# A change to a kernel

A Trainium2 kernel in raw Bass. Each change is traced through the code before it is run; then its result is given, and at the end why.

## The inputs

From the reference program:

~~~python
kernel_name = 'mk_seq_preln_d1_jaxref_r8_251525'
_drawn_inputs = setup_inputs
def setup_inputs(seed: int=0):
    np.random.seed(seed)
    _w = jnp.asarray
    def _L0_attn_setup():
        import jax, jax.numpy as jnp
        import numpy as np
        B, S, IN_DIM, D_MODEL, NUM_HEADS = (4, 256, 128, 128, 16)
        HEAD_DIM = D_MODEL // NUM_HEADS
        CAUSAL = True
        NEG = -9000000000000000.0
        def _xavier(key, shape):
            fan_out, fan_in = shape
            limit = (6.0 / (fan_in + fan_out)) ** 0.5
            return jax.random.uniform(key, shape, jnp.float32, -limit, limit)
        key = jax.random.key(seed)
        ks = jax.random.split(key, 5)
        x = jax.random.normal(ks[0], (B, S, IN_DIM), jnp.float32)
        Wq = _xavier(ks[1], (D_MODEL, IN_DIM))
        Wk = _xavier(ks[2], (D_MODEL, IN_DIM))
        Wv = _xavier(ks[3], (D_MODEL, IN_DIM))
        Wo = _xavier(ks[4], (D_MODEL, D_MODEL))
        bq = jnp.zeros((D_MODEL,), jnp.float32)
        bk = jnp.zeros((D_MODEL,), jnp.float32)
        bv = jnp.zeros((D_MODEL,), jnp.float32)
        bo = jnp.zeros((D_MODEL,), jnp.float32)
        return {'x': x, 'Wq': Wq, 'bq': bq, 'Wk': Wk, 'bk': bk, 'Wv': Wv, 'bv': bv, 'Wo': Wo, 'bo': bo}
    _L0_attn_in = _L0_attn_setup()
    def _L0_ffn_setup():
        import jax, jax.numpy as jnp
        import numpy as np
        B, S, H, I, E = (2, 512, 128, 64, 8)
        key = jax.random.key(seed)
        ks = jax.random.split(key, 5)
        scale_h = 1.0 / np.sqrt(H)
        scale_i = 1.0 / np.sqrt(I)
        return {'hidden_states': jax.random.normal(ks[0], (B, S, H), dtype=jnp.float32), 'gate_w': jax.random.normal(ks[1], (E, H), dtype=jnp.float32) * scale_h, 'w_gate': jax.random.normal(ks[2], (E, I, H), dtype=jnp.float32) * scale_h, 'w_up': jax.random.normal(ks[3], (E, I, H), dtype=jnp.float32) * scale_h, 'w_down': jax.random.normal(ks[4], (E, H, I), dtype=jnp.float32) * scale_i}
    _L0_ffn_in = _L0_ffn_setup()
    _d = {'L0_attn_x': _L0_attn_in['x'], 'L0_attn_Wq': _L0_attn_in['Wq'], 'L0_attn_bq': _L0_attn_in['bq'], 'L0_attn_Wk': _L0_attn_in['Wk'], 'L0_attn_bk': _L0_attn_in['bk'], 'L0_attn_Wv': _L0_attn_in['Wv'], 'L0_attn_bv': _L0_attn_in['bv'], 'L0_attn_Wo': _L0_attn_in['Wo'], 'L0_attn_bo': _L0_attn_in['bo'], 'L0_ffn_gate_w': _L0_ffn_in['gate_w'], 'L0_ffn_w_gate': _L0_ffn_in['w_gate'], 'L0_ffn_w_up': _L0_ffn_in['w_up'], 'L0_ffn_w_down': _L0_ffn_in['w_down']}
    _x0 = _d['L0_attn_x']
    _d['L0_attn_x'] = jax.random.normal(jax.random.fold_in(jax.random.key(seed), 1), (4, 1024, 128), dtype=_x0.dtype)
    del _x0
    return _d
def setup_inputs(seed=0):
    import zlib
    import numpy as np
    out = dict(_drawn_inputs(seed))
    spreads = {'L0_attn_bq': (0.0, 0.1),
     'L0_attn_bk': (0.0, 0.1),
     'L0_attn_bv': (0.0, 0.1),
     'L0_attn_bo': (0.0, 0.1)}
    factors = {}
    for name, (base, spread) in spreads.items():
        noise = np.random.default_rng([zlib.crc32(name.encode()), seed]).standard_normal(out[name].shape)
        drawn = base * np.exp(spread * noise) if base else spread * noise
        out[name] = jnp.asarray(drawn.astype(out[name].dtype))
    for name, factor in factors.items():
        out[name] = (out[name] * factor).astype(out[name].dtype)
    return out
~~~

## The kernel

This version passes the check below.

~~~python
import concourse.bass as bass
from concourse import mybir
from contextlib import ExitStack
FP32 = mybir.dt.float32
BF16 = mybir.dt.bfloat16
ALU = mybir.AluOpType
ACT = mybir.ActivationFunctionType
AX = mybir.AxisListType
P = 128
BATCH, SEQ, DIM = 4, 1024, 128
HEADS, HD = 16, 8
EXPERTS, INNER = 8, 64
PAIRS = EXPERTS // 2
HALF = 512
TPH = HALF // P
TILES = BATCH * SEQ // P
STEPS = BATCH * SEQ // HALF
GH = 4
UNITS = BATCH * HEADS // GH
UPB = UNITS // BATCH
PART_ROWS = ((0, 3), (3, 2), (5, 1))
ROWS = 6 * HD
ROWS_M = ROWS + 3
INV_COLS = HEADS * SEQ // P
EPS = 1e-5
SCALE = float(HD) ** -0.5
MASKED = -1e30
LOWEST = -3e38
SLOTS = [(c, j, max(0, P * j - HALF * c), HALF - max(0, P * j - HALF * c))
         for c in range(2) for j in range(TPH * (c + 1))]
DIAG = [i for i, (c, j, _, _) in enumerate(SLOTS) if j >= TPH * c]
LAST = {c: max(i for i, s in enumerate(SLOTS) if s[0] == c) for c in range(2)}
LOADS = [(i, rg, s, 1) for i, sl in enumerate(SLOTS) if sl[3] > HALF // 2 for s in range(2) for rg in range(2)]
LOADS += [(i, rg, 0, 2) for i, sl in enumerate(SLOTS) if sl[3] <= HALF // 2 for rg in range(2)]
LOADS.sort(key=lambda l: (l[0], l[2], l[1]))
NL = len(LOADS)
SLOT_LOADS = [[n for n, l in enumerate(LOADS) if l[0] == i] for i in range(len(SLOTS))]
PIECES = []
PIECES.append((P, 0, [(qt, s, P * qt, True) for qt in (0, 4) for s in range(2)]))
PIECES.append((2 * P, 0, [(1, s, 0, True) for s in range(2)]))
PIECES.append((P, 0, [(qt, s, P * qt, True) for qt in (2, 6) for s in range(2)]))
PIECES.append((2 * P, 1, [(2, s, 0, False) for s in range(2)]))
PIECES += [(HALF, 0, [(3, s, 0, True)]) for s in range(2)]
NC0 = len(PIECES)
PIECES.append((2 * P, 0, [(5, s, HALF, True) for s in range(2)]))
PIECES.append((2 * P, 1, [(6, s, HALF, False) for s in range(2)]))
PIECES += [(HALF, 0, [(7, s, HALF, True)]) for s in range(2)]
PIECES += [(HALF, 2, [(qt, s, 0, False)]) for qt in range(4, 8) for s in range(2)]
NP = len(PIECES)
ORDER = "PSPSSVSSPSVSSaVPSSSPVPSSSPSVSPSSVSPSSVPSSPVSSPVbSSSPVPSSPSVSPSSSSPSPSVSS"
LATE = 3
NB = 4
def unit_order(u):
    out = []
    seen = {"S": 0, "V": 0, "P": 0}
    for letter in ORDER:
        n = seen.get(letter, 0)
        seen[letter] = n + 1
        if letter == "S":
            out.append(("load", u, n))
        elif letter == "V":
            if n >= LATE:
                out.append(("values", u, n - LATE))
            elif u:
                out.append(("values", u - 1, len(SLOTS) - LATE + n))
        elif letter == "a":
            out.append(("turn", u, 1))
        elif u + 1 < UNITS:
            out.append(("piece", u + 1, n) if letter == "P" else ("turn", u + 1, 0))
    assert seen["S"] == NL and seen["V"] == len(SLOTS) and seen["P"] == NP
    if u == UNITS - 1:
        out += [("values", u, len(SLOTS) - LATE + n) for n in range(LATE)]
    return out
LEAD = [("piece", 0, n) for n in range(NP)]
LEAD.insert(NC0 + 3, ("turn", 0, 0))
ORDERS = [unit_order(u) for u in range(UNITS)]
USES = [e for e in LEAD + [e for o in ORDERS for e in o] if e[0] in ("piece", "turn")]
USE = {e: r for r, e in enumerate(USES)}
def slot_at(u, i):
    return u * len(SLOTS) + i
def load_at(u, n):
    return u * NL + n
def slot_loaded(u, i):
    return load_at(u, SLOT_LOADS[i][-1]) + 1
def diag_at(u, i):
    return u * len(DIAG) + DIAG.index(i) + 1
def layer_kernel(nc, x, wq_t, wk_t, wv_t, wo_t, bq, bk, bv, bo, gate_t, wg_t, wu_t, wd_t, out):
    split = nc.dram_tensor("split_parts", (2, 3, UNITS, HD, GH * SEQ), BF16, kind="Internal").ap()
    inverse = nc.dram_tensor("inverse_sums", (UNITS * GH, SEQ), FP32, kind="Internal").ap()
    sums = nc.dram_tensor("value_sums", (UNITS, GH, HD + 1, SEQ), FP32, kind="Internal").ap()
    x_tiles = x.rearrange("b (n p) f -> p (b n) f", p=P)
    out_tiles = out.rearrange("b (n p) f -> p (b n) f", p=P)
    ctx = ExitStack()
    with ctx:
        def sb(name, shape, dt=FP32):
            return ctx.enter_context(nc.sbuf_tensor(name, shape, dt))
        def sem(name):
            return ctx.enter_context(nc.semaphore(name))
        w_qkv = sb("w_qkv", [P, 3, DIM])
        w_o = sb("w_o", [P, DIM])
        w_gate = sb("w_gate", [P, EXPERTS])
        w_g = sb("w_g", [P, EXPERTS * INNER])
        w_u = sb("w_u", [P, EXPERTS * INNER])
        w_d = sb("w_d", [P, PAIRS, DIM])
        b_qk = sb("b_qk", [P, 2])
        b_v = sb("b_v", [P, 1])
        b_o = sb("b_o", [P, DIM])
        ident = sb("ident", [P, P])
        ident_b = sb("ident_b", [P, P], BF16)
        pick = sb("pick", [P, 2, P], BF16)
        shade = sb("shade", [P, 2, P], BF16)
        shut = sb("shut", [EXPERTS, EXPERTS * INNER], BF16)
        ramp = sb("ramp", [P, TPH, EXPERTS])
        minus_half = sb("minus_half", [P, TPH])
        x_sb = sb("x_sb", [P, TILES, DIM])
        v_all = sb("v_all", [P, BATCH, SEQ // P, UPB * GH, HD + 1])
        stats = sb("stats", [P, 2, TPH, 6])
        moments = sb("moments", [P, 2, TPH, 2])
        spread = sb("spread", [P, 2, TPH])
        rstd = sb("rstd", [P, 2, TPH])
        xn = sb("xn", [P, 2, TPH, DIM])
        xn_t = sb("xn_t", [P, 2, HALF])
        qk = sb("qk", [P, 2, 2, HALF])
        rest = sb("rest", [P, 2, 2, HALF])
        part = sb("part", [P, 2, 2, 3, HALF], BF16)
        q_rows = sb("q_rows", [P, 3, 2, SEQ], BF16)
        k_rows = sb("k_rows", [P, 3, 2, SEQ], BF16)
        prob = sb("prob", [P, NB, GH, HALF])
        top_p = sb("top_p", [P, 3, SEQ // P, GH])
        top = sb("top", [P, 2, TPH, GH])
        top_rest = sb("top_rest", [P, 2, TPH, GH])
        top_part = sb("top_part", [P, 2, TPH, 2, 3, 2], BF16)
        top_rows = sb("top_rows", [12, 2, HALF], BF16)
        sum_sb = sb("sum_sb", [P, 2, HALF])
        numer, denom = qk[:, 0, :, :], qk[:, 1, :, :]
        attn = rest[:, 0, :, :]
        inv = sb("inv", [P, BATCH, INV_COLS])
        best = sb("best", [P, 2, TPH])
        hit = sb("hit", [P, 2, TPH, EXPERTS])
        first = sb("first", [P, 2, TPH])
        refused = sb("refused", [P, 2, TPH, EXPERTS], BF16)
        refused_t = sb("refused_t", [EXPERTS, HALF], BF16)
        weight = sb("weight", [P, 2, TPH])
        xs = sb("xs", [P, 2, TPH, DIM])
        xs_t = sb("xs_t", [P, 2, HALF])
        hidden, silu = prob[:, 0, :, :], prob[:, 1, 0:2, :]
        y = sb("y", [P, 2, TPH, DIM])
        ps = ctx.enter_context(nc.psum_tensor("ps", [P, 8, HALF], FP32))
        BANK_V = 3
        BANK_PROJ, BANK_TURN, BANK_ROUTE, BANK_GATE, BANK_UP, BANK_DOWN = 5, 6, 7, (0, 1), (2, 4), 3
        def pair_banks(r):
            return slice(4 + 2 * (r % 2), 6 + 2 * (r % 2))
        def pair_of(name):
            return [sem(name + "_0"), sem(name + "_1")]
        weights_in = sem("weights_in")
        bias_in = sem("bias_in")
        bv_wide_set = sem("bv_wide_set")
        bias_mm = sem("bias_mm")
        bias_set = sem("bias_set")
        qkv_in = sem("qkv_in")
        x_in = [sem(f"x_in_{n}") for n in range(STEPS)]
        k_rows_set = sem("k_rows_set")
        const_set = sem("const_set")
        v_ones_set = sem("v_ones_set")
        top_low_set = sem("top_low_set")
        bank_v_set = sem("bank_v_set")
        moments_set = pair_of("moments_set")
        rstd_set = pair_of("rstd_set")
        xn_set = pair_of("xn_set")
        turned = pair_of("turned")
        xn_t_set = pair_of("xn_t_set")
        qk_mm = pair_of("qk_mm")
        v_mm = pair_of("v_mm")
        qk_set = pair_of("qk_set")
        part2_set = pair_of("part2_set")
        part3_set = pair_of("part3_set")
        v_set = pair_of("v_set")
        split_out = pair_of("split_out")
        dve_chain = sem("dve_chain")
        pool_chain = sem("pool_chain")
        rows_in = [sem(f"rows_in_{k}") for k in range(3)]
        top_in = [[sem(f"top_in_{k}_{c}") for c in range(2)] for k in range(3)]
        load_mm = sem("load_mm")
        exp_done = sem("exp_done")
        diag_done = sem("diag_done")
        values_mm = sem("values_mm")
        sum_set = sem("sum_set")
        sum_out = pair_of("sum_out")
        use_mm = sem("use_mm")
        use_free = sem("use_free")
        top_set = sem("top_set")
        top_part_set = sem("top_part_set")
        bo_added = sem("bo_added")
        attn_in = pair_of("attn_in")
        sums_in = sem("sums_in")
        inv_set = sem("inv_set")
        inv_out = sem("inv_out")
        attn_set = sem("attn_set")
        proj_mm = sem("proj_mm")
        moments3 = sem("moments3")
        rstd3 = sem("rstd3")
        xn3 = sem("xn3")
        xn_turned = sem("xn_turned")
        xn_t3 = sem("xn_t3")
        logit_mm = sem("logit_mm")
        best_set = sem("best_set")
        tanh_set = sem("tanh_set")
        refused_set = sem("refused_set")
        refused_turned = sem("refused_turned")
        refused_t_set = sem("refused_t_set")
        xs_set = sem("xs_set")
        xs_turned = sem("xs_turned")
        xs_t_set = sem("xs_t_set")
        gate_mm = sem("gate_mm")
        up_mm = sem("up_mm")
        silu_set = sem("silu_set")
        hidden_set = sem("hidden_set")
        down_mm = sem("down_mm")
        y_set = sem("y_set")
        y_out = pair_of("y_out")
        def hold(eng, s, value):
            if value > 0:
                eng.wait_ge(s, value)
        class Chain:
            def __init__(self, eng, s):
                self.eng, self.s, self.n = eng, s, 0
            def link(self, ins):
                self.n += 1
                ins.then_inc(self.s, 1)
                self.eng.wait_ge(self.s, self.n)
        FRONT = (4, 7, 8)
        block = ctx.enter_context(nc.Block())
        @block.sync
        def _(sp):
            def load_x(n):
                sp.dma_start(x_sb[:, n * TPH:(n + 1) * TPH, :],
                             x_tiles[:, n * TPH:(n + 1) * TPH, :]).then_inc(x_in[n], 16)
            load_x(0)
            for dst, src in ((w_qkv[:, 0, :], wq_t), (w_qkv[:, 1, :], wk_t), (w_qkv[:, 2, :], wv_t),
                             (b_qk[:, 0:1], bq), (b_qk[:, 1:2], bk)):
                sp.dma_start(dst, src).then_inc(qkv_in, 16)
            for dst, src in ((b_v[:], bv), (w_o[:], wo_t), (b_o[:], bo.to_broadcast((P, DIM)))):
                sp.dma_start(dst, src).then_inc(bias_in, 16)
            for n in range(1, STEPS):
                load_x(n)
            def send_parts(b, h):
                sp.wait_ge(part3_set[h], b + 1)
                sp.dma_start(split[:, :, b * UPB:(b + 1) * UPB, :, :]
                             .rearrange("s n u d (g t) -> (u d g) (s n) t", g=GH)
                             [:, :, h * HALF:(h + 1) * HALF],
                             part[:, h, :, :, :].rearrange("p s n t -> p (s n) t")
                             ).then_inc(split_out[h], 16)
            def load_rows(u):
                k = u % 3
                for rg in range(2):
                    heads = slice(2 * rg * SEQ, (2 * rg + 2) * SEQ)
                    for first_row, n in PART_ROWS:
                        q_part = {3: 0, 2: 1, 1: 2}[n]
                        rows = slice(64 * rg + first_row * HD, 64 * rg + (first_row + n) * HD)
                        sp.dma_start(q_rows[rows, k, :, :].rearrange("p s t -> p (s t)"),
                                     split[0, q_part:q_part + 1, u, :, heads].to_broadcast((n, HD, 2 * SEQ))
                                     ).then_inc(rows_in[k], 16)
                        sp.dma_start(k_rows[rows, k, :, :].rearrange("p s t -> p (s t)"),
                                     split[1, 0:n, u, :, heads]).then_inc(rows_in[k], 16)
            def send_top(u, c):
                k = u % 3
                sp.wait_ge(use_free, USE["turn", u, c] + 1)
                for rg in range(2):
                    sp.dma_start(q_rows[64 * rg + ROWS:64 * rg + ROWS_M, k, :, c * HALF:(c + 1) * HALF],
                                 top_rows[6 * rg:6 * rg + 6, c, :]).then_inc(top_in[k][c], 16)
            def send_sums(u, c):
                sp.wait_ge(sum_set, 2 * u + c + 1)
                for g in range(GH):
                    sp.dma_start(sums[u, g, :, c * HALF:(c + 1) * HALF],
                                 sum_sb[32 * g:32 * g + HD + 1, c, :]).then_inc(sum_out[c], 16)
            for b in range(BATCH - 1):
                for h in range(2):
                    send_parts(b, h)
            for h in range(2):
                sp.wait_ge(split_out[h], 16)
            sp.wait_ge(k_rows_set, 1)
            load_rows(0)
            for h in range(2):
                send_parts(BATCH - 1, h)
            load_rows(1)
            for dst, src in ((w_gate[:], gate_t), (w_g[:], wg_t), (w_u[:], wu_t),
                             (w_d[:], wd_t.rearrange("(q r) f -> r q f", q=PAIRS))):
                sp.dma_start(dst, src).then_inc(weights_in, 16)
            for h in range(2):
                sp.wait_ge(split_out[h], 16 * BATCH)
            send_top(0, 0)
            def step(u, between=None):
                send_top(u, 1)
                if between:
                    between()
                if u + 2 < UNITS:
                    hold(sp, load_mm, load_at(u, 0))
                    load_rows(u + 2)
                send_sums(u, 0)
                if u + 1 < UNITS:
                    send_top(u + 1, 0)
                send_sums(u, 1)
            def load_sums(b):
                sp.dma_start(inv[:, b, :], sums[b * UPB:(b + 1) * UPB, :, HD, :]
                             .rearrange("u g (c t) -> (u g) c t", t=INV_COLS)).then_inc(sums_in, 16)
            def store_inverse(b):
                sp.dma_start(inverse[b * HEADS:(b + 1) * HEADS, :]
                             .rearrange("h (c t) -> h c t", t=INV_COLS), inv[:, b, :]).then_inc(inv_out, 16)
            def load_attn(b, h):
                tokens = slice(h * HALF, (h + 1) * HALF)
                sp.dma_start(numer[:, h, :], sums[b * UPB:(b + 1) * UPB, :, 0:HD, tokens]
                             .rearrange("u g d t -> (u g) d t")).then_inc(attn_in[h], 16)
                sp.dma_start(denom[:, h, :], inverse[b * HEADS:(b + 1) * HEADS, None, tokens]
                             .to_broadcast((HEADS, HD, HALF))).then_inc(attn_in[h], 16)
            def first_attn():
                sp.wait_ge(inv_out, 16)
                load_attn(0, 0)
                load_attn(0, 1)
                for b in range(1, BATCH - 1):
                    store_inverse(b)
            for u in range(UNITS - 1):
                step(u)
                if u == UNITS - 3:
                    for c in range(2):
                        sp.wait_ge(sum_out[c], 64 * UPB * (BATCH - 1))
                    for b in range(BATCH - 1):
                        load_sums(b)
            sp.wait_ge(inv_set, 1)
            store_inverse(0)
            step(UNITS - 1, first_attn)
            for c in range(2):
                sp.wait_ge(sum_out[c], 64 * UNITS)
            load_sums(BATCH - 1)
            def store(b, h):
                sp.wait_ge(y_set, b * 2 + h + 1)
                sp.dma_start(out_tiles[:, b * (2 * TPH) + h * TPH:b * (2 * TPH) + (h + 1) * TPH, :],
                             y[:, h, :, :]).then_inc(y_out[h], 16)
            def reload(b):
                for h in range(2):
                    sp.wait_ge(attn_set, b * 2 + h + 1)
                    load_attn(b + 1, h)
                    store(b, h)
            sp.wait_ge(inv_out, 16 * (BATCH - 1))
            reload(0)
            sp.wait_ge(inv_set, 2)
            store_inverse(BATCH - 1)
            sp.wait_ge(inv_out, 16 * BATCH)
            for b in range(1, BATCH - 1):
                reload(b)
            for h in range(2):
                store(BATCH - 1, h)
            for h in range(2):
                sp.wait_ge(y_out[h], 16 * BATCH)
        @block.gpsimd
        def _(pool):
            chain = Chain(pool, pool_chain)
            g = nc.gpsimd
            chain.link(g.memset(ident[:], 0.0))
            chain.link(g.affine_select(out=ident[:], in_=ident[:], pattern=[[-1, P]], base=0,
                                       channel_multiplier=1, compare_op=ALU.not_equal, fill=1.0))
            g.tensor_copy(ident_b[:], ident[:]).then_inc(const_set, 1)
            g.memset(minus_half[:], -0.5).then_inc(const_set, 1)
            for e in range(EXPERTS):
                last = g.memset(ramp[:, :, e:e + 1], float(EXPERTS - e))
            last.then_inc(const_set, 1)
            chain.link(g.memset(shut[:], MASKED))
            chain.link(g.affine_select(out=shut[:], in_=shut[:], pattern=[[1, EXPERTS * INNER]], base=0,
                                       channel_multiplier=-INNER, compare_op=ALU.is_ge, fill=0.0))
            g.affine_select(out=shut[:], in_=shut[:], pattern=[[-1, EXPERTS * INNER]], base=INNER - 1,
                            channel_multiplier=INNER, compare_op=ALU.is_ge, fill=0.0).then_inc(const_set, 1)
            def rsqrt(h, dst_sem):
                chain.link(g.tensor_scalar(spread[:, h, :], moments[:, h, :, 1], EPS, None, ALU.add))
                g.tensor_tensor(rstd[:, h, :], spread[:, h, :], minus_half[:], ALU.pow).then_inc(dst_sem, 1)
            pool.wait_ge(const_set, 4)
            def rsqrt1(b, h):
                pool.wait_ge(moments_set[h], b + 1)
                rsqrt(h, rstd_set[h])
            def third(b, h):
                pool.wait_ge(part2_set[h], b + 1)
                g.tensor_tensor(part[:, h, :, 2, :], rest[:, h, :, :], part[:, h, :, 1, :],
                                ALU.subtract).then_inc(part3_set[h], 1)
            rsqrt1(0, 0)
            rsqrt1(0, 1)
            rsqrt1(1, 0)
            g.memset(k_rows[:], -1.0).then_inc(k_rows_set, 1)
            chain.link(g.memset(pick[:], 0.0))
            chain.link(g.memset(shade[:], 0.0))
            for rg in range(2):
                rows = slice(64 * rg, 64 * rg + 64)
                for e in range(2):
                    chain.link(g.affine_select(out=pick[rows, e, :], in_=pick[rows, e, :], pattern=[[-1, P]],
                                               base=64 * e, channel_multiplier=1, compare_op=ALU.not_equal,
                                               fill=1.0))
                    chain.link(g.affine_select(out=shade[rows, e, :], in_=shade[rows, e, :], pattern=[[-1, P]],
                                               base=64 * e, channel_multiplier=1, compare_op=ALU.is_ge,
                                               fill=MASKED))
            g.memset(v_all[:, :, :, :, HD:HD + 1], 1.0).then_inc(v_ones_set, 1)
            for b in range(BATCH - 1):
                rsqrt1(b + 1, 1)
                third(b, 0)
                if b + 2 < BATCH:
                    rsqrt1(b + 2, 0)
                third(b, 1)
            third(BATCH - 1, 0)
            third(BATCH - 1, 1)
            def split_top(u, c):
                pool.wait_ge(top_set, 2 * u + c + 1)
                if u:
                    pool.wait_ge(use_mm, USE["turn", u - 1, c] + 1)
                src = top[:, c].rearrange("p i (r s) -> p i r s", r=2)
                rest_of = top_rest[:, c].rearrange("p i (r s) -> p i r s", r=2)
                parts = top_part[:, c]
                chain.link(g.tensor_copy(parts[:, :, :, 0, :], src))
                chain.link(g.tensor_tensor(rest_of, src, parts[:, :, :, 0, :], ALU.subtract))
                chain.link(g.tensor_copy(parts[:, :, :, 1, :], rest_of))
                g.tensor_tensor(parts[:, :, :, 2, :], rest_of, parts[:, :, :, 1, :],
                                ALU.subtract).then_inc(top_part_set, 1)
            split_top(0, 0)
            def add_bo(i):
                for j in range(TPH):
                    last = g.tensor_tensor(x_sb[:, i * TPH + j, :], x_sb[:, i * TPH + j, :], b_o[:], ALU.add)
                last.then_inc(bo_added, 1)
            pool.wait_ge(bias_set, 1)
            for i in range(STEPS):
                add_bo(i)
            split_top(0, 1)
            def step(u, between=None):
                for i in range(len(SLOTS)):
                    if between:
                        between(i)
                    if i in DIAG:
                        pool.wait_ge(exp_done, slot_loaded(u, i))
                        blockv = prob[:, i % NB, :, 0:P]
                        g.affine_select(out=blockv, in_=blockv, pattern=[[0, GH], [1, P]], base=0,
                                        channel_multiplier=-1, compare_op=ALU.is_ge,
                                        fill=0.0).then_inc(diag_done, 1)
                    if i == 3 and u + 1 < UNITS:
                        split_top(u + 1, 0)
                if u + 1 < UNITS:
                    split_top(u + 1, 1)
            def weigh(b, h):
                pool.wait_ge(attn_in[h], b * 32 + 32)
                g.tensor_tensor(attn[:, h, :], numer[:, h, :], denom[:, h, :], ALU.mult).then_inc(attn_set, 1)
            def rsqrt3(n, h):
                pool.wait_ge(moments3, n)
                rsqrt(h, rstd3)
            def lead_in(i):
                if i == FRONT[0]:
                    weigh(0, 0)
                    weigh(0, 1)
                    rsqrt3(1, 0)
            for u in range(UNITS - 1):
                step(u)
            step(UNITS - 1, lead_in)
            rsqrt3(2, 1)
            for b in range(BATCH - 1):
                for h in range(2):
                    weigh(b + 1, h)
                    rsqrt3(b * 2 + h + 3, h)
        @block.scalar
        def _(act):
            a = nc.scalar
            act.wait_ge(qkv_in, 16 * 5)
            def copy_xn(b, h):
                act.wait_ge(turned[h], b + 1)
                hold(act, v_mm[h], b)
                a.activation(xn_t[:, h, :], ps[:, 4 * h, :], ACT.Copy).then_inc(xn_t_set[h], 1)
            def copy_qkv(b, h):
                act.wait_ge(qk_mm[h], b + 1)
                hold(act, part2_set[h], b)
                for side in range(2):
                    a.activation(qk[:, h, side, :], ps[:, 4 * h + 1 + side, :], ACT.Identity,
                                 bias=b_qk[:, side:side + 1])
                hold(act, split_out[h], b * 16)
                for side in range(2):
                    last = a.activation(part[:, h, side, 0, :], ps[:, 4 * h + 1 + side, :], ACT.Identity,
                                        bias=b_qk[:, side:side + 1])
                last.then_inc(qk_set[h], 1)
                act.wait_ge(v_mm[h], b + 1)
                a.activation(v_all[:, b, h * TPH:(h + 1) * TPH, :, 0:HD],
                             ps[:, 4 * h + 3, :].rearrange("p (j g d) -> p j g d", j=TPH, d=HD),
                             ACT.Copy).then_inc(v_set[h], 1)
            copy_xn(0, 0)
            for b in range(BATCH - 1):
                copy_xn(b, 1)
                copy_qkv(b, 0)
                copy_xn(b + 1, 0)
                copy_qkv(b, 1)
            copy_xn(BATCH - 1, 1)
            copy_qkv(BATCH - 1, 0)
            copy_qkv(BATCH - 1, 1)
            def take_sums(u, c):
                act.wait_ge(values_mm, slot_at(u, LAST[c]) + 1)
                hold(act, sum_out[c], 64 * u)
                a.activation(sum_sb[:, c, :], ps[:, BANK_V, :], ACT.Copy).then_inc(sum_set, 1)
            def step(u, between=None):
                for n, (i, rg, s, heads) in enumerate(LOADS):
                    cols = SLOTS[i][3]
                    act.wait_ge(load_mm, load_at(u, n) + 1)
                    if n == SLOT_LOADS[i][0]:
                        hold(act, values_mm, slot_at(u, i) - NB + 1)
                    g0 = 2 * rg + s
                    a.activation(prob[:, i % NB, g0:g0 + heads, 0:cols],
                                 ps[:, load_at(u, n) % 3, 0:heads * cols].rearrange("p (s t) -> p s t", s=heads),
                                 ACT.Exp, scale=SCALE).then_inc(exp_done, 1)
                    if n == SLOT_LOADS[i][-1]:
                        if i == 1 and u:
                            take_sums(u - 1, 1)
                        if i == LAST[0] + 2:
                            take_sums(u, 0)
                        if between:
                            between(i)
            for u in range(UNITS - 1):
                step(u)
            def copy_xn3(n, h):
                act.wait_ge(xn_turned, n)
                a.activation(xn_t[:, h, :], ps[:, BANK_TURN, :], ACT.Copy).then_inc(xn_t3, 1)
            def tanh(n, h):
                act.wait_ge(best_set, n)
                a.activation(weight[:, h, :], best[:, h, :], ACT.Tanh, scale=0.5).then_inc(tanh_set, 1)
            def copy_refused(n):
                act.wait_ge(refused_turned, n)
                a.activation(refused_t[:], ps[0:EXPERTS, BANK_ROUTE, :].bitcast(BF16)[:, HALF:],
                             ACT.Copy).then_inc(refused_t_set, 1)
            def copy_xs(n, h):
                act.wait_ge(xs_turned, n)
                a.activation(xs_t[:, h, :], ps[:, BANK_TURN, :], ACT.Copy).then_inc(xs_t_set, 1)
            def lead_in(i):
                if i == FRONT[1] + 1:
                    copy_xn3(1, 0)
                if i == FRONT[2] + 1:
                    tanh(1, 0)
            step(UNITS - 1, lead_in)
            take_sums(UNITS - 1, 1)
            def back(n4, pr):
                act.wait_ge(gate_mm, n4 + pr + 1)
                hold(act, hidden_set, n4 + pr - 1)
                a.activation(silu[:, pr % 2, :], ps[:, BANK_GATE[pr % 2], :], ACT.Silu).then_inc(silu_set, 1)
            copy_refused(1)
            copy_xs(1, 0)
            for n in range(1, STEPS + 1):
                n4, h = 4 * (n - 1), (n - 1) % 2
                more = n < STEPS
                back(n4, 0)
                if more:
                    copy_xn3(n + 1, 1 - h)
                back(n4, 1)
                if more:
                    tanh(n + 1, 1 - h)
                back(n4, 2)
                back(n4, 3)
                if more:
                    copy_refused(n + 1)
                    copy_xs(n + 1, 1 - h)
        @block.vector
        def _(dve):
            chain = Chain(dve, dve_chain)
            v = nc.vector
            def count_moments(src, h, done):
                for i in range(TPH):
                    last = v.bn_stats(stats[:, h, i, :], src(i))
                chain.link(last)
                for i in range(TPH):
                    last = v.bn_aggr(moments[:, h, i, :], stats[:, h, i, :])
                last.then_inc(done, 1)
            def normalise(src, h, done):
                for i in range(TPH):
                    last = v.tensor_scalar(xn[:, h, i, :], src(i), moments[:, h, i, 0:1], rstd[:, h, i:i + 1],
                                           ALU.subtract, ALU.mult)
                last.then_inc(done, 1)
            def x_of(b, h):
                return lambda i: x_sb[:, b * (2 * TPH) + h * TPH + i, :]
            def measure(b, h):
                dve.wait_ge(x_in[2 * b + h], 16)
                count_moments(x_of(b, h), h, moments_set[h])
            def scale(b, h):
                hold(dve, turned[h], b)
                dve.wait_ge(rstd_set[h], b + 1)
                normalise(x_of(b, h), h, xn_set[h])
            def take_parts(b, h):
                hold(dve, split_out[h], b * 16)
                hold(dve, part3_set[h], b)
                dve.wait_ge(qk_set[h], b + 1)
                chain.link(v.tensor_tensor(rest[:, h, :, :], qk[:, h, :, :], part[:, h, :, 0, :],
                                           ALU.subtract))
                v.tensor_copy(part[:, h, :, 1, :], rest[:, h, :, :]).then_inc(part2_set[h], 1)
            v.memset(top_p[:], LOWEST).then_inc(top_low_set, 1)
            measure(0, 0)
            measure(0, 1)
            scale(0, 0)
            dve.wait_ge(bias_in, 16 * 3)
            v.tensor_copy(xs[:, 0, 0, :], b_v[:].to_broadcast((P, DIM))).then_inc(bv_wide_set, 1)
            measure(1, 0)
            dve.wait_ge(bias_mm, 1)
            v.tensor_tensor(b_o[:], b_o[:], ps[:, 7, 0:DIM], ALU.add).then_inc(bias_set, 1)
            scale(0, 1)
            for b in range(BATCH - 1):
                measure(b + 1, 1)
                scale(b + 1, 0)
                take_parts(b, 0)
                if b + 2 < BATCH:
                    measure(b + 2, 0)
                scale(b + 1, 1)
                take_parts(b, 1)
            take_parts(BATCH - 1, 0)
            take_parts(BATCH - 1, 1)
            dve.wait_ge(v_set[0], BATCH)
            v.memset(ps[:, BANK_V, :], 0.0).then_inc(bank_v_set, 1)
            dve.wait_ge(top_low_set, 1)
            def piece(n, r):
                width, place, blocks = PIECES[n]
                banks = ps[:, pair_banks(r), :]
                if width == P:
                    qts = slice(blocks[0][0], blocks[2][0] + 1, blocks[2][0] - blocks[0][0])
                    return v.tensor_reduce(
                        top_p[:, place, qts, :].rearrange("p x (r s) -> p r x s", r=2),
                        banks.rearrange("p r (x s t) -> p r x s t", x=2, s=2), AX.X, ALU.max)
                qt, s = blocks[0][0], blocks[0][1]
                if width == 2 * P:
                    return v.tensor_reduce(top_p[:, place, qt, :],
                                           banks.rearrange("p r (s t) -> p (r s) t", s=2), AX.X, ALU.max)
                return v.tensor_reduce(top_p[:, place, qt, s:s + 3:2], banks, AX.X, ALU.max)
            def turn(c, r):
                src = ps[0:12, pair_banks(r).start, :].bitcast(BF16)[:, 0:HALF]
                return v.tensor_copy(top_rows[:, c, :], src)
            def join(u, c):
                if u:
                    dve.wait_ge(top_part_set, 2 * (u - 1) + c + 1)
                v.tensor_reduce(top[:, c].rearrange("p i g -> p (i g)"),
                                top_p[:, 0:2 + c, c * TPH:(c + 1) * TPH, :].rearrange("p r i g -> p (i g) r"),
                                AX.X, ALU.max).then_inc(top_set, 1)
            def take(e):
                kind, u, n = e
                r = USE[e]
                if kind == "turn" and u:
                    dve.wait_ge(top_in[(u - 1) % 3][n], 32 * ((u - 1) // 3 + 1))
                if kind == "piece" and n in (0, NC0) and u:
                    dve.wait_ge(top_set, 2 * (u - 1) + 2)
                dve.wait_ge(use_mm, r + 1)
                ins = piece(n, r) if kind == "piece" else turn(n, r)
                ins.then_inc(use_free, 1)
                if kind == "piece" and n in (NC0 - 1, NP - 1):
                    dve.wait_ge(use_free, r + 1)
                    join(u, 0 if n == NC0 - 1 else 1)
            def invert(b0, b1):
                v.reciprocal(inv[:, b0:b1], inv[:, b0:b1]).then_inc(inv_set, 1)
            for e in LEAD:
                take(e)
            for u in range(UNITS):
                if u == UNITS - 1:
                    dve.wait_ge(sums_in, 16 * (BATCH - 1))
                    invert(0, BATCH - 1)
                for e in ORDERS[u]:
                    if e[0] in ("piece", "turn"):
                        take(e)
            def x1_of(b, h):
                return x_sb[:, b * (2 * TPH) + h * TPH:b * (2 * TPH) + (h + 1) * TPH, :]
            def residual(n, b, h):
                dve.wait_ge(bo_added, n)
                dve.wait_ge(proj_mm, n)
                chain.link(v.tensor_tensor(x1_of(b, h), ps[:, BANK_PROJ, :].rearrange("p (n f) -> p n f", n=TPH),
                                           x1_of(b, h), ALU.add))
                count_moments(x_of(b, h), h, moments3)
                dve.wait_ge(rstd3, n)
                normalise(x_of(b, h), h, xn3)
            def route(n, h):
                dve.wait_ge(logit_mm, n)
                logits = ps[:, BANK_ROUTE, 0:TPH * EXPERTS].rearrange("p (n e) -> p n e", n=TPH)
                v.tensor_reduce(best[:, h, :], logits, AX.X, ALU.max).then_inc(best_set, 1)
                dve.wait_ge(best_set, n)
                chain.link(v.tensor_tensor(hit[:, h], logits,
                                           best[:, h, :, None].to_broadcast((P, TPH, EXPERTS)), ALU.is_equal))
                chain.link(v.tensor_tensor(hit[:, h], hit[:, h], ramp[:], ALU.mult))
                chain.link(v.tensor_reduce(first[:, h, :], hit[:, h], AX.X, ALU.max))
                v.tensor_tensor(refused[:, h], hit[:, h],
                                first[:, h, :, None].to_broadcast((P, TPH, EXPERTS)),
                                ALU.not_equal).then_inc(refused_set, 1)
                dve.wait_ge(tanh_set, n)
                chain.link(v.tensor_scalar(weight[:, h, :], weight[:, h, :], 0.5, 0.5, ALU.mult, ALU.add))
                for i in range(TPH):
                    last = v.tensor_scalar(xs[:, h, i, :], xn[:, h, i, :], weight[:, h, i:i + 1], None, ALU.mult)
                last.then_inc(xs_set, 1)
            def back(n4, pr):
                dve.wait_ge(up_mm, n4 + pr + 1)
                dve.wait_ge(silu_set, n4 + pr + 1)
                v.tensor_tensor(hidden[:, pr, :], ps[:, BANK_UP[pr % 2], :], silu[:, pr % 2, :],
                                ALU.mult).then_inc(hidden_set, 1)
            def finish(n, b, h):
                dve.wait_ge(down_mm, n)
                hold(dve, y_out[h], b * 16)
                v.tensor_tensor(y[:, h, :, :], ps[:, BANK_DOWN, :].rearrange("p (n f) -> p n f", n=TPH),
                                x1_of(b, h), ALU.add).then_inc(y_set, 1)
            residual(1, 0, 0)
            route(1, 0)
            residual(2, 0, 1)
            for n in range(1, STEPS + 1):
                b, h = divmod(n - 1, 2)
                n4 = 4 * (n - 1)
                if n == 3:
                    dve.wait_ge(sums_in, 16 * BATCH)
                    invert(BATCH - 1, BATCH)
                back(n4, 0)
                back(n4, 1)
                if n < STEPS:
                    route(n + 1, 1 - h)
                back(n4, 2)
                back(n4, 3)
                if n + 2 <= STEPS:
                    residual(n + 2, b + 1, h)
                finish(n, b, h)
        @block.tensor
        def _(pe):
            mm = nc.tensor.matmul
            pe.wait_ge(const_set, 4)
            pe.wait_ge(qkv_in, 16 * 5)
            def turn_tiles(src, bank):
                for i in range(TPH):
                    last = nc.tensor.transpose(ps[:, bank, i * P:(i + 1) * P], src[:, i, :], ident[:])
                return last
            def turn1(b, h):
                pe.wait_ge(xn_set[h], b + 1)
                hold(pe, xn_t_set[h], b)
                turn_tiles(xn[:, h], 4 * h).then_inc(turned[h], 1)
            def project_qk(b, h):
                pe.wait_ge(xn_t_set[h], b + 1)
                hold(pe, qk_set[h], b)
                for side in range(2):
                    last = mm(ps[:, 4 * h + 1 + side, :], w_qkv[:, side, :], xn_t[:, h, :], start=True, stop=True)
                last.then_inc(qk_mm[h], 1)
            def project_v(b, h):
                hold(pe, v_set[h], b)
                for i in range(TPH):
                    last = mm(ps[:, 4 * h + 3, i * P:(i + 1) * P], xn_t[:, h, i * P:(i + 1) * P],
                              w_qkv[:, 2, :], start=True, stop=True)
                last.then_inc(v_mm[h], 1)
            turn1(0, 0)
            pe.wait_ge(bv_wide_set, 1)
            mm(ps[:, 7, 0:DIM], xs[:, 0, 0, :], w_o[:], start=True, stop=True).then_inc(bias_mm, 1)
            pe.wait_ge(bias_set, 1)
            for b in range(BATCH):
                project_qk(b, 0)
                turn1(b, 1)
                project_v(b, 0)
                project_qk(b, 1)
                if b + 1 < BATCH:
                    turn1(b + 1, 0)
                project_v(b, 1)
            for h in range(2):
                pe.wait_ge(qk_set[h], BATCH)
                pe.wait_ge(v_set[h], BATCH)
            def piece(u, n, r):
                width, _, blocks = PIECES[n]
                k = u % 3
                first_bank = pair_banks(r).start
                masked = [blk[3] for blk in blocks]
                for m, (qt, s, k0, _) in enumerate(blocks):
                    for rg in range(2):
                        rows = slice(64 * rg, 64 * rg + ROWS)
                        last = mm(ps[:, first_bank + rg, m * width:(m + 1) * width],
                                  q_rows[rows, k, s, qt * P:(qt + 1) * P],
                                  k_rows[rows, k, s, k0:k0 + width],
                                  start=(m == 0), stop=not masked[0], skip_group_check=True)
                if masked[0]:
                    for e in range(2):
                        for rg in range(2):
                            rows = slice(64 * rg, 64 * rg + 64)
                            dst = (ps[:, first_bank + rg, :].rearrange("p (m t) -> p m t", t=width)
                                   [:, :, width - P + 64 * e:width])
                            last = mm(dst, pick[rows, e, :],
                                      shade[rows, e, None, 64 * e:P].to_broadcast((64, len(blocks), P - 64 * e)),
                                      start=False, stop=True, skip_group_check=True)
                return last
            def turn(c, r):
                bank_b = ps[0:12, pair_banks(r).start, :].bitcast(BF16)
                for i in range(TPH):
                    last = nc.tensor.transpose(bank_b[:, i * P:(i + 1) * P],
                                               top_part[:, c, i].rearrange("p r n s -> p (r n s)"), ident_b[:])
                return last
            def use(e):
                kind, u, n = e
                r = USE[e]
                if kind == "turn":
                    pe.wait_ge(top_part_set, 2 * u + n + 1)
                elif n == 0:
                    pe.wait_ge(rows_in[u % 3], 192 * (u // 3 + 1))
                hold(pe, use_free, r - 1)
                ins = piece(u, n, r) if kind == "piece" else turn(n, r)
                ins.then_inc(use_mm, 1)
            def load(u, n):
                i, rg, s, heads = LOADS[n]
                c, j, q0, cols = SLOTS[i]
                k = u % 3
                l = load_at(u, n)
                if n == SLOT_LOADS[i][0] and j == 0:
                    pe.wait_ge(top_in[k][c], 32 * (u // 3 + 1))
                hold(pe, exp_done, l - 2)
                rows = slice(64 * rg, 64 * rg + ROWS_M)
                for m in range(heads):
                    last = mm(ps[:, l % 3, m * cols:(m + 1) * cols],
                              k_rows[rows, k, s + m, j * P:(j + 1) * P],
                              q_rows[rows, k, s + m, c * HALF + q0:(c + 1) * HALF],
                              start=True, stop=True)
                last.then_inc(load_mm, 1)
            def values(u, i):
                c, j, q0, n = SLOTS[i]
                b, first_head = u // UPB, (u % UPB) * GH
                if j == 0:
                    hold(pe, sum_set, 2 * u + c)
                if i in DIAG:
                    pe.wait_ge(diag_done, diag_at(u, i))
                else:
                    pe.wait_ge(exp_done, slot_loaded(u, i))
                for g in range(GH):
                    last = mm(ps[32 * g:32 * g + HD + 1, BANK_V, q0:HALF], v_all[:, b, j, first_head + g, :],
                              prob[:, i % NB, g, 0:n], start=(j == 0), stop=(i == LAST[c]))
                last.then_inc(values_mm, 1)
            pe.wait_ge(v_ones_set, 1)
            pe.wait_ge(bank_v_set, 1)
            for e in LEAD:
                use(e)
            def project3(n, h):
                pe.wait_ge(attn_set, n)
                for i in range(TPH):
                    last = mm(ps[:, BANK_PROJ, i * P:(i + 1) * P], attn[:, h, i * P:(i + 1) * P], w_o[:],
                              start=True, stop=True)
                last.then_inc(proj_mm, 1)
            def turn_xn(n, h):
                pe.wait_ge(xn3, n)
                turn_tiles(xn[:, h], BANK_TURN).then_inc(xn_turned, 1)
            def logits(n, h):
                pe.wait_ge(xn_t3, n)
                for i in range(TPH):
                    last = mm(ps[:, BANK_ROUTE, i * EXPERTS:(i + 1) * EXPERTS], xn_t[:, h, i * P:(i + 1) * P],
                              w_gate[:], start=True, stop=True)
                last.then_inc(logit_mm, 1)
            def turn_refused(n, h):
                pe.wait_ge(refused_set, n)
                turned_rows = ps[0:EXPERTS, BANK_ROUTE, :].bitcast(BF16)[:, HALF:]
                for i in range(TPH):
                    last = nc.tensor.transpose(turned_rows[:, i * P:(i + 1) * P], refused[:, h, i, :], ident_b[:])
                last.then_inc(refused_turned, 1)
            def turn_xs(n, h):
                pe.wait_ge(xs_set, n)
                turn_tiles(xs[:, h], BANK_TURN).then_inc(xs_turned, 1)
            def back(n, n4, h, pr):
                if pr == 0:
                    pe.wait_ge(xs_t_set, n)
                    pe.wait_ge(refused_t_set, n)
                cols = slice(pr * P, (pr + 1) * P)
                hold(pe, silu_set, n4 + pr - 1)
                gate = ps[:, BANK_GATE[pr % 2], :]
                mm(gate, w_g[:, cols], xs_t[:, h, :], start=True, stop=False)
                mm(gate, shut[:, cols], refused_t[:], start=False, stop=True).then_inc(gate_mm, 1)
                hold(pe, hidden_set, n4 + pr - 1)
                mm(ps[:, BANK_UP[pr % 2], :], w_u[:, cols], xs_t[:, h, :], start=True, stop=True
                   ).then_inc(up_mm, 1)
            def down(n, n4):
                pe.wait_ge(hidden_set, n4 + PAIRS)
                hold(pe, y_set, n - 1)
                for i in range(TPH):
                    for pr in range(PAIRS):
                        last = mm(ps[:, BANK_DOWN, i * P:(i + 1) * P], hidden[:, pr, i * P:(i + 1) * P],
                                  w_d[:, pr, :], start=(pr == 0), stop=(pr == PAIRS - 1))
                last.then_inc(down_mm, 1)
            def lead_in(i):
                if i == FRONT[0]:
                    pe.wait_ge(use_free, len(USES))
                    pe.wait_ge(weights_in, 16 * 4)
                    project3(1, 0)
                if i == FRONT[1]:
                    turn_xn(1, 0)
                if i == FRONT[2]:
                    logits(1, 0)
                    project3(2, 1)
            for u in range(UNITS):
                for e in ORDERS[u]:
                    if e[0] == "load":
                        load(u, e[2])
                    elif e[0] == "values":
                        values(e[1], e[2])
                        if e[1] == UNITS - 1:
                            lead_in(e[2])
                    else:
                        use(e)
            turn_refused(1, 0)
            turn_xs(1, 0)
            pe.wait_ge(exp_done, load_at(UNITS, 0))
            pe.wait_ge(sum_set, 2 * UNITS)
            for n in range(1, STEPS + 1):
                n4, h = 4 * (n - 1), (n - 1) % 2
                more = n < STEPS
                back(n, n4, h, 0)
                if more:
                    turn_xn(n + 1, 1 - h)
                back(n, n4, h, 1)
                if more:
                    logits(n + 1, 1 - h)
                back(n, n4, h, 2)
                back(n, n4, h, 3)
                if n + 2 <= STEPS:
                    project3(n + 2, h)
                if more:
                    turn_refused(n + 1, 1 - h)
                    turn_xs(n + 1, 1 - h)
                down(n, n4)
def kernel(L0_attn_x, L0_attn_Wq, L0_attn_bq, L0_attn_Wk, L0_attn_bk, L0_attn_Wv, L0_attn_bv, L0_attn_Wo,
           L0_attn_bo, L0_ffn_gate_w, L0_ffn_w_gate, L0_ffn_w_up, L0_ffn_w_down):
    import numpy as np
    import concourse.bacc as bacc
    from concourse.bass_utils import run_bass_kernel_spmd
    def t(w):
        return np.ascontiguousarray(np.asarray(w).T)
    def by_unit(w):
        return np.ascontiguousarray(w.reshape(-1, HEADS // GH, GH, HD).transpose(0, 1, 3, 2)).reshape(-1, DIM)
    rows = EXPERTS * INNER
    given = {
        "x": np.asarray(L0_attn_x),
        "wq_t": by_unit(t(L0_attn_Wq)), "wk_t": by_unit(t(L0_attn_Wk)), "wv_t": t(L0_attn_Wv), "wo_t": t(L0_attn_Wo),
        "bq": by_unit(np.asarray(L0_attn_bq)).reshape(DIM, 1), "bk": by_unit(np.asarray(L0_attn_bk)).reshape(DIM, 1),
        "bv": np.asarray(L0_attn_bv).reshape(DIM, 1), "bo": np.asarray(L0_attn_bo).reshape(1, DIM),
        "gate_t": t(L0_ffn_gate_w),
        "wg_t": t(np.asarray(L0_ffn_w_gate).reshape(rows, DIM)),
        "wu_t": t(np.asarray(L0_ffn_w_up).reshape(rows, DIM)),
        "wd_t": np.ascontiguousarray(np.asarray(L0_ffn_w_down).transpose(0, 2, 1)).reshape(rows, DIM),
    }
    nc = bacc.Bacc("TRN2", target_bir_lowering=False, num_devices=1)
    args = [nc.dram_tensor(n, a.shape, FP32, kind="ExternalInput").ap() for n, a in given.items()]
    out = nc.dram_tensor("out", (BATCH, SEQ, DIM), FP32, kind="ExternalOutput").ap()
    layer_kernel(nc, *args, out)
    r = run_bass_kernel_spmd(nc, [given], core_ids=[0])
    return r.results[0]["out"]
~~~

## The check

Each version is built for the chip and then run in the instruction-level simulator with its race detector on. The run must end, and the outputs must be finite and agree with the reference within bounds. A version can fail by a data race, a semaphore race, a deadlock, NaN or inf, wrong values, a read of memory that it has not written, or a refusal by the build. The simulator fills memory that was never written with NaN and refuses most reads of bytes that still belong to an earlier tile.

## Change 1, to the kernel above

~~~diff
--- before.py
+++ after.py
@@ -47,9 +47,9 @@
 PIECES += [(HALF, 0, [(7, s, HALF, True)]) for s in range(2)]
 PIECES += [(HALF, 2, [(qt, s, 0, False)]) for qt in range(4, 8) for s in range(2)]
 NP = len(PIECES)
-ORDER = "PSPSSVSSPSVSSaVPSSSPVPSSSPSVSPSSVSPSSVPSSPVSSPVbSSSPVPSSPSVSPSSSSPSPSVSS"
+ORDER = "PSSSPSPSSVPSSVVaSSSPPVVSSSPSSPSSPSSSPSSPSVVPSSSPVVPSSPSVSPSSSbSPSPSSVVSS"
 LATE = 3
-NB = 4
+NB = 5
 def unit_order(u):
     out = []
     seen = {"S": 0, "V": 0, "P": 0}
@@ -430,11 +430,11 @@
                         between(i)
                     if i in DIAG:
                         pool.wait_ge(exp_done, slot_loaded(u, i))
-                        blockv = prob[:, i % NB, :, 0:P]
+                        blockv = prob[:, slot_at(u, i) % NB, :, 0:P]
                         g.affine_select(out=blockv, in_=blockv, pattern=[[0, GH], [1, P]], base=0,
                                         channel_multiplier=-1, compare_op=ALU.is_ge,
                                         fill=0.0).then_inc(diag_done, 1)
-                    if i == 3 and u + 1 < UNITS:
+                    if i == 4 and u + 1 < UNITS:
                         split_top(u + 1, 0)
                 if u + 1 < UNITS:
                     split_top(u + 1, 1)
@@ -500,13 +500,13 @@
                     if n == SLOT_LOADS[i][0]:
                         hold(act, values_mm, slot_at(u, i) - NB + 1)
                     g0 = 2 * rg + s
-                    a.activation(prob[:, i % NB, g0:g0 + heads, 0:cols],
+                    a.activation(prob[:, slot_at(u, i) % NB, g0:g0 + heads, 0:cols],
                                  ps[:, load_at(u, n) % 3, 0:heads * cols].rearrange("p (s t) -> p s t", s=heads),
                                  ACT.Exp, scale=SCALE).then_inc(exp_done, 1)
                     if n == SLOT_LOADS[i][-1]:
                         if i == 1 and u:
                             take_sums(u - 1, 1)
-                        if i == LAST[0] + 2:
+                        if i == LAST[0] + 3:
                             take_sums(u, 0)
                         if between:
                             between(i)
@@ -526,9 +526,9 @@
                 act.wait_ge(xs_turned, n)
                 a.activation(xs_t[:, h, :], ps[:, BANK_TURN, :], ACT.Copy).then_inc(xs_t_set, 1)
             def lead_in(i):
-                if i == FRONT[1] + 1:
+                if i == FRONT[1] + 3:
                     copy_xn3(1, 0)
-                if i == FRONT[2] + 1:
+                if i == FRONT[2] + 3:
                     tanh(1, 0)
             step(UNITS - 1, lead_in)
             take_sums(UNITS - 1, 1)
@@ -812,7 +812,7 @@
                     pe.wait_ge(exp_done, slot_loaded(u, i))
                 for g in range(GH):
                     last = mm(ps[32 * g:32 * g + HD + 1, BANK_V, q0:HALF], v_all[:, b, j, first_head + g, :],
-                              prob[:, i % NB, g, 0:n], start=(j == 0), stop=(i == LAST[c]))
+                              prob[:, slot_at(u, i) % NB, g, 0:n], start=(j == 0), stop=(i == LAST[c]))
                 last.then_inc(values_mm, 1)
             pe.wait_ge(v_ones_set, 1)
             pe.wait_ge(bank_v_set, 1)
~~~

### Trace

1. The hunks, in order.
   - `ORDER` is rewritten. It touches the issue order of loads, values, pieces and turns, and through `USES` the parity of banks 4-5 and 6-7. `NB` goes from 4 to 5, which touches the `prob` shape and the `values_mm` hold.
   - Pool: the diagonal block index becomes `slot_at(u, i) % NB`, and `split_top(u + 1, 0)` moves from i == 3 to i == 4.
   - ACT: exp output uses the new index, and `take_sums(u, 0)` moves from after slot 5 to after slot 6.
   - ACT `lead_in`: `copy_xn3` moves from slot 8 to 10, `tanh` from 9 to 11.
   - PE `values` reads `prob` by the new index.

2. Counts. `SLOTS` has 12 entries, `DIAG` = 0-3 and 8-11, `LAST` = {0:3, 1:11}. Slots 0, 1 and 4-9 have four loads each, slots 2, 3, 10, 11 two each, so NL = 40. `NC0` = 6, NP = 18. The new string, numbered: P1 S1-3 P2 S4 P3 S5-6 V1 P4 S7-8 V2 V3 a S9-11 P5 P6 V4 V5 S12-14 P7 S15-16 P8 S17-18 P9 S19-21 P10 S22-23 P11 S24 V6 V7 P12 S25-27 P13 V8 V9 P14 S28-29 P15 S30 V10 S31 P16 S32-34 b S35 P17 S36 P18 S37-38 V11 V12 S39-40. That is 40, 12 and 18, so the assert holds.

3. Space. `prob` grows by 4·512·4 = 8192 B to 40960 B. The large others: `x_sb` 16384, `v_all` 18432, `part`, `q_rows`, `k_rows` 12288 each, `qk` and `rest` 8192 each. With all small tensors the sum is about 172060 B, far under the roughly 208 KiB that the Trainium skill's SBUF page gives as usable.

4. Do all users of `prob` agree on the buffer? Exp, affine_select and `values` all use `slot_at(u, i) % 5`. A plain i % 5 would clash at the unit seam: slots 10, 11 of one unit and 0, 1 of the next would share buffers 0 and 1. With the global index, slot G reuses the buffer of G-5, and `hold(act, values_mm, slot_at(u, i) - NB + 1)` waits for G-4 completed values, which includes G-5. Values of a diagonal slot wait on `diag_done`, so the Pool write is covered as well.

5. Can PE and ACT lock over this? Load l waits exp of l-3 (`exp_done >= l - 2`). With B = 12u, the unit starts with values count B-3. Slot 2 (S9) needs B-2, which is V1; S9's exp is first needed by S12. Slot 3 needs V2, slot 4 V3, both before S9. Slot 5 (S17) needs V4, slot 6 V5, both before S12. Slot 7 (S25) needs V6, issued after S24, while S28 is the first load to need that exp. Slot 8 needs V7, slot 9 (S33) V8, slot 10 (S37) V9, slot 11 (S39) V10. All come early enough. At the seam, the next slots 0 and 1 need B+8 and B+9, given by V11 and V12.

6. Does every V find its loads issued? V1-V3 are slots 9-11 of the unit before. V4, V5 are slots 0, 1 (through S8, after S11). V6, V7 are slots 2, 3 (through S12). V8, V9 are slots 4, 5 (through S20, after S27). V10 is slot 6 (S24, after S30). V11, V12 are slots 7, 8 (S28 and S32, after S38). Yes. For u = 0, V1-V3 are empty and the same table holds.

7. Bank 3 handover. `take_sums(u - 1, 1)` after exp S8 needs V3, which needs no exp beyond S8. V4 then holds `sum_set` 2u. `take_sums(u, 0)` now follows exp S24 and needs `values_mm` B+4, meaning V7. V8 holds `sum_set` 2u+1. Between V7 and V8 come S25-27, and S27 needs only exp S24. The exps of S21-24 need V5 only. No cycle, and the read still lies between V7 and V8. `hold(act, sum_out[c], 64 * u)` asks for the previous unit's sends, already reachable for SP.

8. Pool move. After i == 3's diagonal nothing happens at i == 4 before `split_top`, since 4 is not in `DIAG`; the instruction order is the same. It waits for join(u+1, 0), which follows P6, placed before V4. Diagonals 0-3 precede it and diagonal 8 is needed only at V12. Turn b at S34 needs this split, and turn a needs `split_top(u, 1)` from the end of the previous Pool step, whose join follows P18 of that unit. Both are met.

9. SP. `send_sums(u-1, 1)` needs the sum after V3; then `send_top(u, 1)` needs turn a, which stands after V3, and S13 needs its `top_in`. Between them stand V4 and V5, free of SP's later work. `load_rows(u+2)` follows and holds `load_mm >= 40u`, so loads of unit u-1, which used that third of `q_rows`, are finished. `send_sums(u, 0)` needs exp S24, then `send_top(u+1, 0)` needs b. S1 of the next unit waits on it with no loop back.

10. Could the new interleaving break the use banks or `top_p`? `hold(pe, use_free, r - 1)` and `use_mm` are computed from `USES`, so they follow the string. Pieces 0 and `NC0` wait for join(u, 1) through `top_set`; turns carry their own `top_in` wait before `top_rows` is rewritten. These close.

11. Last unit, u = 15. V8 runs `lead_in(4)`: `project3(1, 0)` waits `attn_set`, from Pool at i == 4 after diagonal 3; `attn_in` comes from SP after turn a and `inv_out`. V8 is not diagonal, so Pool waiting in `rsqrt3(1, 0)` does not block it. V11 runs `turn_xn`. V12 (slot 8) gets diagonal 8 after Pool is released, then `logits(1, 0)` waits `xn_t3`.

12. Is ACT able to reach `copy_xn3` at slot 10? It must finish exp S37 and S38, loaded before V11; slot 10 needs count 186, met by V9. `xn_turned` comes after V11. So logits proceed, then S39-40. A shift to slot 11 would have waited for S40, issued after logits, and locked; slot 10 is the last one that works. `tanh` at slot 11 follows exp S40 and waits `best_set`, which needs only logits. DVE waits for `tanh_set` without holding up S39-40.

13. Aliases. `hidden` is `prob[:, 0]`, `silu` is `prob[:, 1, 0:2]`. Slots 190 and 191 now live in exactly buffers 0 and 1. Is their last read before reuse? ACT's `take_sums(15, 1)` waits `values_mm` 192 before any `back`, PE waits `sum_set` 32 before gate matmuls, and DVE waits `silu_set` and `up_mm`. Both overwrites are ordered after the reads.

14. Weighing: no fault found. The riskiest new accesses are `copy_xn3` at slot 10, closed by S38 standing before V11, and reuse of `prob` 0 and 1 by `hidden` and `silu`, closed by `act.wait_ge(values_mm, slot_at(u, LAST[c]) + 1)`. Arithmetic is untouched. The forecast is a pass.

Verdict before the run: it passes the check (chance of passing: 94 in 100).

### Result

The version passed the check. It also gave the right result on a Trainium2 chip.

## Why change 1 passed

A near version failed with a data race:

~~~text
RaceCondition: Single-core race (core 0)
WRITE(prob) without proper synchronization with prior op WRITE(prob) which is Pool instruction #107, but this WRITE is only synchronized with Pool instructions through #105.
Prior Instruction I-792 :  PL TensorScalarAffineSelect wait:S[exp_done]>=38 out=[dt.float32@prob_set:[[10240, 128], [512, 4], [1, 128]]] in=[R[Pool_zero], dt.float32@prob_set:[[10240, 128], [512, 4], [1, 128]]] base=0 pattern=[[0, 4], [1, 128]] channel_multiplier=-1 compare_op=AluOpType.is_ge fill_value=nan  update:S[diag_done]++1
[cut]
~~~

From that version to this one:

~~~diff
--- before.py
+++ after.py
@@ -431,5 +431,5 @@
                     if i in DIAG:
                         pool.wait_ge(exp_done, slot_loaded(u, i))
-                        blockv = prob[:, i % NB, :, 0:P]
+                        blockv = prob[:, slot_at(u, i) % NB, :, 0:P]
                         g.affine_select(out=blockv, in_=blockv, pattern=[[0, GH], [1, P]], base=0,
                                         channel_multiplier=-1, compare_op=ALU.is_ge,
@@ -501,5 +501,5 @@
                         hold(act, values_mm, slot_at(u, i) - NB + 1)
                     g0 = 2 * rg + s
-                    a.activation(prob[:, i % NB, g0:g0 + heads, 0:cols],
+                    a.activation(prob[:, slot_at(u, i) % NB, g0:g0 + heads, 0:cols],
                                  ps[:, load_at(u, n) % 3, 0:heads * cols].rearrange("p (s t) -> p s t", s=heads),
                                  ACT.Exp, scale=SCALE).then_inc(exp_done, 1)
@@ -527,7 +527,7 @@
                 a.activation(xs_t[:, h, :], ps[:, BANK_TURN, :], ACT.Copy).then_inc(xs_t_set, 1)
             def lead_in(i):
-                if i == FRONT[1] + 1:
+                if i == FRONT[1] + 3:
                     copy_xn3(1, 0)
-                if i == FRONT[2] + 1:
+                if i == FRONT[2] + 3:
                     tanh(1, 0)
             step(UNITS - 1, lead_in)
@@ -813,5 +813,5 @@
                 for g in range(GH):
                     last = mm(ps[32 * g:32 * g + HD + 1, BANK_V, q0:HALF], v_all[:, b, j, first_head + g, :],
-                              prob[:, i % NB, g, 0:n], start=(j == 0), stop=(i == LAST[c]))
+                              prob[:, slot_at(u, i) % NB, g, 0:n], start=(j == 0), stop=(i == LAST[c]))
                 last.then_inc(values_mm, 1)
             pe.wait_ge(v_ones_set, 1)
~~~

Raising `NB` to 5 most easily breaks the seam between units. The guard `hold(act, values_mm, slot_at(u, i) - NB + 1)` counts slots across all units. With G as the global slot, it proves that `values` of G-5 finished, so it protects only a buffer last used by G-5 or earlier. The index `slot_at(u, i) % NB`, used by exp, the Pool select and `values` alike, makes that true.

The near version indexed with `i % NB`. The message's Pool select waits `exp_done` >= 38, which is slot 10 of unit 0, in buffer 0. Slot 0 of unit 1 also took buffer 0, but its hold was `values_mm` >= 8, covering slots 0-7. The message does not name the later write. It is likely that slot's exp, whose load was issued after `values` of slot 8. That would explain why Pool was ordered through #105 (likely slot 8's select) and not #107 (slot 10's).

With the global index, slot 12 takes buffer 2, last used by slot 7, and a count of 8 covers it. Slot 10's buffer 0 returns at slot 15, which holds for 11 and so for slot 10's `values`, itself behind `diag_done`. The old kernel was safe with `i % NB` because 12 is a multiple of 4, so both indices agree. The rule comes from the code, and the message confirms it.

The trace in hindsight. The forecast was right. Step 4 decided it: it named the clash of slots 10, 11 with 0, 1 of the next unit under a plain `i % 5`, and closed it with the global index and the `values_mm` hold. The near run shows that hazard for slot 10. Recounted: 40 loads, 172060 B, the order positions of step 2, the count 186 of step 12, and buffers 0 and 1 for slots 190 and 191. The pass settles the lock questions of steps 5, 7, 9, 11 and 12. Step 12's claim that a copy after slot 11 would lock follows from the code but was not run.

To carry over. When a ring's depth changes, check whether it still divides the slots per unit: if it does not, and the wait counts slots globally and goes back only by the ring's depth, every reader and writer must index the ring by that same global count.
